# A change to a kernel

A Trainium2 kernel in raw Bass. Each change is traced through the code before it is run; then its result is given, and at the end why.

## The inputs

From the reference program:

~~~python
kernel_name = 'mk_adaln_d1_jaxref_r8_4039b0'
~~~

The reference program's inputs, by name, type and shape:

~~~text
L0_attn_x: float32 [8, 1024, 128]
L0_attn_qkv_w: float32 [128, 384]
L0_attn_qkv_b: float32 [384]
L0_attn_out_w: float32 [128, 128]
L0_attn_out_b: float32 [128]
L0_attn_proj: float32 [16, 8, 64]
L0_ffn_gate_w: float32 [8, 128]
L0_ffn_gate_b: float32 [8]
L0_ffn_expert_bias: float32 [8]
L0_ffn_w1: float32 [8, 128, 512]
L0_ffn_b1: float32 [8, 512]
L0_ffn_w2: float32 [8, 512, 128]
L0_ffn_b2: float32 [8, 128]
L0_c: float32 [8, 128]
L0_wmod: float32 [128, 768]
~~~

## The kernel

This version passes the check below. Parts that the changes do not touch are left out, as marked.

~~~python
from contextlib import ExitStack
import concourse.bass as bass
from concourse import mybir
P = 128
BATCH, SEQ, E = 8, 1024, 128
HEADS, HD, FEAT = 16, 8, 64
EXPERTS, DFF = 8, 512
CHUNKS = DFF // P
COL_B1, COL_B2 = DFF, DFF + CHUNKS
WW = COL_B2 + E
TOKENS = BATCH * SEQ
TILES = TOKENS // P
UNROLL = 4
GROUPS = TILES // UNROLL
PER_BATCH = SEQ // P
PAIRS = HEADS // 2
HW = HD + 1
WIN = 32
VH = 2 * HW
VW = HEADS * VH + 8
PARTS = 3
ROWS2 = 2 * HD
SLOT_A, SLOT_W = (0, 1, 2, 0, 1, 0), (0, 0, 0, 1, 1, 2)
STACK = len(SLOT_A) * ROWS2
SW = PAIRS * VH + 16
REGION = TOKENS + P
RW = 400
COL_X, COL_G, COL_ID = E, 2 * E, 3 * E
FTILES = TILES + EXPERTS
FUNROLL = 8
NOWHERE = 16384.0
EPS_LN, EPS_NORM = 1e-5, 1e-6
BIG = 3.0e38
# ... lines 34 to 39 left out
AX = mybir.AxisListType
def wait(eng, sem, value):
    if isinstance(value, int) and value <= 0:
        return
    eng.wait_ge(sem, value)
def adaln_block(nc, x, qkv_w, qkv_b, out_w, out_b, proj, gate_w, gate_b, expert_bias, w1, b1, w2, b2, c, wmod, out):
    ctx = ExitStack()
    with ctx:
        def sb(name, shape, dt=F32):
            return ctx.enter_context(nc.sbuf_tensor(name, shape, dt))
        def pb(name, shape):
            return ctx.enter_context(nc.psum_tensor(name, shape, F32))
# ... lines 52 to 57 stand in the diff
        earlier = sb("earlier", [P, P], BF16)
        ones = sb("ones", [P, P], BF16)
        batch_sel = sb("batch_sel", [BATCH, BATCH, P])
        iota_i = sb("iota_i", [P, 256], I32)
        tile_no = sb("tile_no", [P, FTILES])
        expert_no = sb("expert_no", [P, EXPERTS])
        expert_rank = sb("expert_rank", [P, EXPERTS])
        region_at = sb("region_at", [P, EXPERTS])
        before = sb("before", [P, EXPERTS, EXPERTS])
        token_no = sb("token_no", [P, TILES])
        row_no = sb("row_no", [P, 1])
        eps_ln = sb("eps_ln", [P, 1])
        lim_hi = sb("lim_hi", [P, GROUPS + 1])
        lim_lo = sb("lim_lo", [P, GROUPS + 1])
        pad_rows = sb("pad_rows", [P, RW])
        wqkv_sb = sb("wqkv_sb", [P, 3 * E])
        qb_col = sb("qb_col", [P, 1])
        kb_col = sb("kb_col", [P, 1])
        vb_row = sb("vb_row", [P, E])
# ... lines 77 to 83 stand in the diff
        eb_row = sb("eb_row", [P, EXPERTS])
        gbias = sb("gbias", [P, EXPERTS])
        w1_sb = sb("w1_sb", [P, EXPERTS, WW])
        w2_sb = sb("w2_sb", [P, EXPERTS, CHUNKS * E])
        c_sb = sb("c_sb", [BATCH, E])
        c_tmp = sb("c_tmp", [BATCH, 3, E])
        cT = sb("cT", [P, BATCH])
        mod_rows = sb("mod_rows", [BATCH, 6, E])
        mod_bc = sb("mod_bc", [P, GROUPS, 3, E])
        saT = sb("saT", [P, BATCH, 2])
        caT = sb("caT", [P, BATCH, 2])
        wo_g = sb("wo_g", [P, GROUPS, E])
        ob_g = sb("ob_g", [P, GROUPS, E])
        x_in = [sb(f"x_in{k}", [P, E]) for k in range(4)]
# ... lines 98 to 100 left out
        vaug = [sb(f"vaug{k}", [P, VW]) for k in range(4)]
        qfT = [sb(f"qfT{k}", [P, PAIRS, P]) for k in range(2)]
        kf_blk = sb("kf_blk", [P, PAIRS, 2, P])
        kf = [sb(f"kf{k}", [P, HEADS * FEAT]) for k in range(2)]
        scoresT = sb("scoresT", [P, HEADS, P])
        split_r = sb("split_r", [P, 2, P])
        parts = [sb(f"parts{k}", [P, PARTS, 2, P], BF16) for k in range(2)]
        stack = [sb(f"stack{k}", [STACK, PAIRS, 2, P], BF16) for k in range(2)]
# ... lines 109 to 115 stand in the diff
        den, o_n, onT = sb("den", [P, 2, HEADS]), sb("o_n", [P, HEADS, HD]), sb("onT", [P, P])
        xg = sb("xg", [P, 4, E])
        stats2, mv2, std2, xn2 = sb("stats2", [P, 6]), sb("mv2", [P, 2]), sb("std2", [P, 2]), sb("xn2", [P, E])
        h_tmp = sb("h_tmp", [P, E])
        stage = [sb(f"stage{k}", [P, RW]) for k in range(4)]
# ... lines 121 to 125 left out
        filled = sb("filled", [P, EXPERTS])
# ... lines 127 to 138 left out
        w1_now = [kf[k][:, 0:WW] for k in range(2)] + [sb(f"w1_now{k}", [P, WW])[:, :] for k in range(2)]
        hidT = [scoresT[:, CHUNKS * k:CHUNKS * k + CHUNKS, :] for k in range(2)]
        y1, y2 = sb("y1", [P, 2, E]), sb("y2", [P, 2, E])
        res = [kf_blk[:, k, 0, :] for k in range(FUNROLL)]
        res_i = [sb(f"res_i{k}", [P, 1], U32) for k in range(FUNROLL)]
        ring = pb("ring", [P, 4, 512])
        o_ps = pb("o_ps", [P, 512])
# ... lines 146 to 152 stand in the diff
            "onT_ready", "onT_done", "proj_ready", "ln2_steps", "std2_done", "xg_done", "h_steps", "payload_done",
            "h2T_ready", "h2T_done", "gate_ready", "gate_steps", "rank_ready", "rank_steps",
# ... lines 155 to 157 left out
        stacked = [s[f"stack{k}"] for k in range(2)]
        x_loaded = [s[f"x_in{k}"] for k in range(4)]
# ... lines 160 to 170 stand in the diff
        def steps(engine, body, first, last):
            lo, hi = 1, GROUPS - 1
            for n in range(first, lo * UNROLL):
                body(n, n // UNROLL, n % UNROLL, lambda k, n=n: 0 <= n + k < TILES)
            with engine.Fori(lo, hi) as i:
                for u in range(UNROLL):
                    body(i * UNROLL + u, i, u, lambda k: True)
            for n in range(hi * UNROLL, last + 1):
                body(n, n // UNROLL, n % UNROLL, lambda k, n=n: 0 <= n + k < TILES)
        def ffn_steps(engine, body):
            last = FTILES // FUNROLL - 1
            for m in range(-3, FUNROLL):
                body(m, m // FUNROLL, m % FUNROLL, lambda k, m=m: 0 <= m + k < FTILES)
            with engine.Fori(1, last) as i:
                for u in range(FUNROLL):
                    body(i * FUNROLL + u, i, u, lambda k: True)
            for m in range(last * FUNROLL, FTILES + 1):
# ... lines 188 to 193 stand in the diff
            return n // 2 + 1 if isinstance(n, int) else 2 * gr + u // 2 + 1
        def settled(eng):
            eng.sem_inc(s["waited"], 1)
        FIRST, LAST = -3, TILES + 2
        block = ctx.enter_context(nc.Block())
        @block.sync
# ... lines 200 to 233 stand in the diff
                    sp.wait_ge(s["ln1_steps"], 4 * n + 4)
                    settled(sp)
                    sp.wait_ge(s["xg_done"], n + 1)
                    settled(sp)
                    sp.dma_start(x_in[u][:, :], x_t[bass.ds(t_now * P, P), :]).then_inc(x_loaded[u], 16)
                if exists(2):
                    t, par = n + 2, u % 2
                    wait(sp, stacked[par], turn2(n, gr, u) * 48)
                    for k, (signal, value) in enumerate((("split_act", 2 * t + 1), ("split_act", 2 * t + 2), ("split_pool", 2 * t + 2))):
                        sp.wait_ge(s[signal], value)
                        if k == 0:
                            settled(sp)
                        sp.dma_start(parts_dram[par, :, k, :, :],
                                     parts[par][:, k, :, :].rearrange("p q t -> p (q t)")).then_inc(s["parts_out"], 16)
                    settled(sp)
                    sp.wait_ge(s["parts_out"], 48 * t + 48)
                    settled(sp)
                    wait(sp, s["kf_ready"], 2 * n + 2)
# ... lines 252 to 257 stand in the diff
                sp.wait_ge(scattered[k], 16 * GROUPS)
            sp.wait_ge(s["pads_out"], 16 * EXPERTS)
            def load_rows(j, u):
                at = sp.value_load(rows_i[0:1, bass.ds(j, 1)], min_val=0, max_val=EXPERTS * REGION - P)
                sp.dma_start(xt[u][:, :], dispatch[bass.ds(at, P), :]).then_inc(xt_loaded[u], 16)
            for u in range(FUNROLL):
                load_rows(u, u)
            with sp.Fori(1, FTILES // FUNROLL) as i:
                for u in range(FUNROLL):
                    sp.wait_ge(s["res_done"], (i - 1) * FUNROLL + u + 1)
                    settled(sp)
                    sp.wait_ge(s["res_i_done"], (i - 1) * FUNROLL + u + 1)
                    settled(sp)
                    load_rows(i * FUNROLL + u, u)
# ... lines 272 to 293 stand in the diff
                            pattern=[[1, P]], channel_multiplier=-1).then_inc(s["pool_consts"], 1)
            g.affine_select(out=batch_sel[:, :, :], in_=batch_sel[:, :, :], compare_op=ALU.not_equal, fill=1.0,
                            base=0, pattern=[[-1, BATCH], [0, P]], channel_multiplier=1).then_inc(s["pool_consts"], 1)
            g.affine_select(out=before[:, :, :], in_=before[:, :, :], compare_op=ALU.is_gt, fill=0.0, base=0,
                            pattern=[[1, EXPERTS], [-1, EXPERTS]], channel_multiplier=0).then_inc(s["pool_consts"], 1)
            g.iota(iota_i[:, 0:FTILES], pattern=[[1, FTILES]], base=0, channel_multiplier=0).then_inc(s["pool_consts"], 1)
            g.iota(iota_i[:, 80:88], pattern=[[-1, EXPERTS]], base=EXPERTS, channel_multiplier=0).then_inc(s["pool_consts"], 1)
            g.iota(iota_i[:, 88:96], pattern=[[REGION, EXPERTS]], base=0, channel_multiplier=0).then_inc(s["pool_consts"], 1)
            g.iota(iota_i[:, 96:97], pattern=[[1, 1]], base=0, channel_multiplier=1).then_inc(s["pool_consts"], 1)
            g.iota(iota_i[:, 128:128 + TILES], pattern=[[P, TILES]], base=0, channel_multiplier=1).then_inc(s["pool_consts"], 1)
            pool.wait_ge(s["dve_setup"], SETUP_DONE)
# ... lines 305 to 310 stand in the diff
                    wait(pool, s["ln2_steps"], 5 * (n - 3) + 1)
                    settled(pool)
                    g.tensor_tensor(xg[:, k, :], x_in[k][:, :], ob_g[:, grp(1), :], ALU.add).then_inc(s["xg_done"], 1)
                if exists(2):
                    t, par = n + 2, u % 2
                    wait(pool, s["split_pool"], 2 * t)
                    pool.wait_ge(s["split_act"], 2 * t + 1)
                    g.tensor_tensor(split_r[:, :, :], qkT[:, par, :, :], parts[par][:, 0, :, :],
                                    ALU.subtract).then_inc(s["split_pool"], 1)
                    pool.wait_ge(s["split_act"], 2 * t + 2)
                    g.tensor_tensor(parts[par][:, 2, :, :], split_r[:, :, :], parts[par][:, 1, :, :],
                                    ALU.subtract).then_inc(s["split_pool"], 1)
                if exists(-1):
                    t, k = n - 1, (u - 1) % 4
                    wait(pool, scattered[k], 16 * grp(-1))
                    settled(pool)
                    g.tensor_copy(stage[k][:, COL_G:COL_G + E], mod_bc[:, grp(-1), 2, :]).then_inc(s["payload_done"], 1)
                    g.tensor_copy(stage[k][:, COL_ID:COL_ID + 1], token_no[:, bass.ds(t, 1)]).then_inc(s["payload_done"], 1)
                    wait(pool, s["h_steps"], 2 * t)
                    pool.wait_ge(s["ln2_steps"], 5 * t + 5)
                    settled(pool)
                    g.tensor_tensor(h_tmp[:, :], xn2[:, :], mod_bc[:, grp(-1), 1, :], ALU.mult).then_inc(s["h_steps"], 1)
                    pool.wait_ge(s["h_steps"], 2 * t + 1)
                    settled(pool)
                    g.tensor_tensor(stage[k][:, 0:E], h_tmp[:, :], mod_bc[:, grp(-1), 0, :],
                                    ALU.add).then_inc(s["h_steps"], 1)
                if exists(-3):
                    t, k = n - 3, (u - 3) % 4
                    pool.wait_ge(s["rank_steps"], 4 * t + 4)
                    pool.wait_ge(s["h_steps"], 2 * t + 2)
                    pool.wait_ge(s["payload_done"], 2 * t + 2)
                    pool.wait_ge(s["ln2_steps"], 5 * t + 1)
                    settled(pool)
                    g.indirect_dma_start(out=dispatch[:, :], out_offset=bass.IndirectOffsetOnAxis(ap=slot_i[k][:, 0:1], axis=0),
                                         in_=stage[k][:, :], in_offset=None).then_inc(scattered[k], 16)
# ... lines 346 to 350 left out
            def finish(j, u, i):
                wait(pool, stored[u], 16 * i)
                pool.wait_ge(s["y_steps"], 3 * j + 3)
                g.tensor_tensor(res[u][:, :], y2[:, u % 2, :], xt[u][:, COL_X:COL_X + E], ALU.add).then_inc(s["res_done"], 1)
# ... lines 355 to 362 left out
            with pool.Fori(1, FTILES // FUNROLL) as i:
                for u in range(FUNROLL):
                    finish(i * FUNROLL + u, u, i)
            for u in range(FUNROLL):
                pool.wait_ge(stored[u], 16 * (FTILES // FUNROLL))
# ... lines 368 to 374 stand in the diff
                    return gr + (u + k) // 4
                if exists(2):
# ... lines 377 to 381 left out
                    a.activation(hT[:, :], m_ps[:, 0:P], ACT.Identity, scale=caT_g(b2_),
                                 bias=saT_g(b2_)).then_inc(s["hT_done"], 1)
                    act.wait_ge(s["qkv_ready"], t + 1)
                    wait(act, s["split_pool"], 2 * n + 1)
                    a.activation(qkT[:, u % 2, 0, :], m_ps[:, 0:P], ACT.Identity, bias=qb_col[:, 0:1]).then_inc(s["qk_done"], 1)
                    a.activation(qkT[:, u % 2, 1, :], m_ps[:, P:2 * P], ACT.Identity, bias=kb_col[:, 0:1]).then_inc(s["qk_done"], 1)
                if exists(2):
                    t, par = n + 2, u % 2
                    wait(act, s["parts_out"], 48 * n + 48)
# ... lines 391 to 399 left out
                base = 2 * (u + 1)
# ... lines 401 to 427 left out
                if exists(0):
                    act.wait_ge(s["o_ready"], n + 1)
                    wait(act, s["oT_ready"], n - 1)
                    a.activation(o_sb[u % 2][:, :], o_ps[:, 0:2 * P], ACT.Copy).then_inc(s["o_copied"], 1)
# ... lines 432 to 438 left out
                if exists(1):
                    t, par = n + 1, (u + 1) % 2
                    wait(act, s["f_ready"], n + 1 - 1)
                    for h in range(2):
                        act.wait_ge(s["kf_ready"], 2 * t + h + 1)
                        a.activation(kf[par][:, 512 * h:512 * h + 512], ring[:, (base + 8 + h) % 4, :],
                                     ACT.Relu).then_inc(s["kf_done"], 1)
            def caT_g(i):
# ... lines 447 to 454 stand in the diff
                if exists(2):
                    act.wait_ge(s["xtT_ready"], m + 3)
                    wait(act, s["hid_ready"], m + 1)
                    a.activation(xtT[:, u % 2, :], m_ps[:, 0:P], ACT.Copy).then_inc(s["xtT_done"], 1)
                if exists(1):
# ... lines 460 to 462 left out
                    for q in range(CHUNKS // 2):
                        a.activation(hidT[k][:, q, :], hid_ps(k, q), ACT.Relu,
                                     bias=w1_now[(u + 1) % 4][:, COL_B1 + q:COL_B1 + q + 1]).then_inc(s["hid_lo_done"], 1)
                if exists(3):
                    wait(act, s["y_steps"], 3 * (m - 1) + 1)
                    settled(act)
                    a.activation(w1_now[(u + 3) % 4], w1_sb[:, e, :], ACT.Copy).then_inc(s["w1_set"], 1)
            act.wait_ge(s["table_steps"], TABLES_DONE)
            act.wait_ge(s["ffn_weights_in"], 16 * N_FFN_LOADS)
            ffn_steps(act, ffn)
        @block.vector
        def _(dve):
            v = nc.vector
            count = [0]
            def setup(ins, chained=True):
                count[0] += 1
# ... lines 479 to 561 stand in the diff
                base = 2 * (u + 1)
                def mask(k):
                    dve.wait_ge(s["s_ready"], 4 * n + k + 1)
                    v.tensor_tensor(scoresT[:, 4 * k:4 * k + 4, :],
                                    ring[:, (base + k) % 4, :].rearrange("p (j t) -> p j t", j=4),
                                    causal[:, None, :].to_broadcast([P, 4, P]), ALU.mult).then_inc(s["s_masked"], 1)
# ... lines 568 to 572 left out
                if exists(3):
                    t, k = n + 3, (u + 3) % 4
                    dve.wait_ge(x_loaded[k], 16 * (grp(3) + 1))
                    v.bn_stats(stats1[:, :], x_in[k][:, :]).then_inc(s["ln1_steps"], 1)
# ... lines 577 to 594 left out
                if exists(-1):
# ... lines 596 to 600 left out
                    v.tensor_scalar(den[:, 0, :].rearrange("p (j h) -> p j h", h=2), sums[:, :, :, HD], EPS_NORM, None, ALU.add).then_inc(s["norm_steps"], 1)
                    dve.wait_ge(s["norm_steps"], 3 * t + 1)
                    v.reciprocal(den[:, 1, :], den[:, 0, :]).then_inc(s["norm_steps"], 1)
                    dve.wait_ge(s["norm_steps"], 3 * t + 2)
                    v.tensor_tensor(o_n[:, :, :].rearrange("p (j h) d -> p j h d", h=2), sums[:, :, :, 0:HD],
                                    den[:, 1, :].rearrange("p (j h) -> p j h", h=2)[:, :, :, None].to_broadcast([P, PAIRS, 2, HD]),
                                    ALU.mult).then_inc(s["norm_steps"], 1)
                if exists(3):
                    t, k, par = n + 3, (u + 3) % 4, (u + 3) % 2
                    dve.wait_ge(s["std1_done"], t + 1)
                    v.reciprocal(std1[:, 1:2], std1[:, 0:1]).then_inc(s["ln1_steps"], 1)
                    dve.wait_ge(s["ln1_steps"], 4 * t + 3)
# ... lines 613 to 618 stand in the diff
                    wait(dve, s["state_steps"], done)
                    wait(dve, s["state_turned"], n)
                    v.tensor_tensor(state_sum[:, :, :], f_ps[:, 0, 0:2 * P].rearrange("p (a f) -> p a f", a=2),
                                    state_sum[:, :, :], ALU.add).then_inc(s["state_steps"], 1)
                    if u == 3:
                        dve.wait_ge(s["state_steps"], done + 1)
                        v.tensor_scalar(state_sum[:, :, :], state_sum[:, :, :], lim_hi[:, bass.ds(gr + 1, 1)],
                                        lim_lo[:, bass.ds(gr + 1, 1)], ALU.min, ALU.max).then_inc(s["state_steps"], 1)
# ... lines 627 to 665 left out
                if exists(-3):
                    t, k = n - 3, (u - 3) % 4
                    v.tensor_tensor_reduce(out=pos_m[:, :], in0=pos[:, :], in1=onehot[:, :], scale=1.0, scalar=0.0,
                                           op0=ALU.mult, op1=ALU.add, accum_out=slot[:, 0:1]).then_inc(s["rank_steps"], 1)
                if exists(-2):
                    t = n - 2
                    dve.wait_ge(s["gate_steps"], 5 * t + 1)
                    v.reduce_max(top[:, :], logits[:, :], AX.X).then_inc(s["gate_steps"], 1)
# ... lines 674 to 678 left out
                if exists(-2):
                    t = n - 2
                    dve.wait_ge(s["gate_steps"], 5 * t + 2)
                    v.scalar_tensor_tensor(out=score[:, :], in0=logits[:, :], scalar=top[:, 0:1], in1=expert_rank[:, :],
                                           op0=ALU.is_equal, op1=ALU.mult).then_inc(s["gate_steps"], 1)
                    dve.wait_ge(s["gate_steps"], 5 * t + 3)
# ... lines 685 to 691 stand in the diff
                ins.then_inc(s["table_steps"], 1)
                dve.wait_ge(s["table_steps"], n_table[0])
            dve.wait_ge(s["rank_steps"], 4 * TILES)
            table(v.tensor_scalar(pad_at[:, :], filled[:, :], row_no[:, 0:1], None, ALU.add))
            assert n_table[0] == PADS_KNOWN
            table(v.tensor_tensor(n_f[:, :], filled[:, :], region_at[:, :], ALU.subtract))
            table(v.tensor_scalar(n_i[:, :], n_f[:, :], float(P - 1), None, ALU.add))
# ... lines 699 to 723 left out
            def ffn(m, gr, u, exists):
# ... lines 725 to 738 left out
                if exists(-1):
                    dve.wait_ge(s["y_steps"], 3 * j + 1)
                    v.tensor_tensor(y2[:, slot_ % 2, :], y1[:, slot_ % 2, :], xt[slot_][:, COL_G:COL_G + E], ALU.mult).then_inc(s["y_steps"], 2)
                if exists(1):
                    relu(3)
                if exists(-1):
                    wait(dve, stored[slot_], 16 * (gr + (u - 1) // FUNROLL))
                    v.tensor_scalar(res_i[slot_][:, :], xt[slot_][:, COL_ID:COL_ID + 1], nowhere[:, bass.ds(j, 1)], None,
                                    ALU.add).then_inc(s["res_i_done"], 1)
            dve.wait_ge(s["ffn_weights_in"], 16 * N_FFN_LOADS)
            ffn_steps(dve, ffn)
        @block.tensor
        def _(pe):
# ... lines 752 to 771 stand in the diff
                    ("oT", -1, [("norm_steps", 3, 3)]),
                    ("onT", -1, [("onT_done", 1, 1)]),
                    ("proj", -1, [("ln2_steps", 5, 1)]),
# ... lines 775 to 793 left out
            def step(n, gr, u, exists):
                def grp(k):
                    return gr + (u + k) // 4
                base = 2 * (u + 1)
# ... lines 798 to 810 left out
                if exists(2):
# ... lines 812 to 814 left out
                    tp(m_ps[:, 0:P], xn1[:, par, :]).then_inc(s["xT_ready"], 1)
# ... lines 816 to 818 left out
                if exists(2):
                    t = n + 2
                    pe.wait_ge(s["hT_done"], t + 1)
# ... lines 822 to 827 stand in the diff
                if exists(-1):
                    small_bank_free("oT", n, exists)
                    pe.wait_ge(s["o_copied"], n)
                    for k in range(2):
                        last = tp(m_ps[:, k * P:(k + 1) * P], o_sb[(u - 1) % 2][:, k * P:(k + 1) * P])
                    last.then_inc(s["oT_ready"], 1)
                def features(signal, k, pos, src):
                    for j in range(4 * k, 4 * k + 4):
# ... lines 836 to 841 stand in the diff
                    for k in range(2):
                        wait(pe, s["s_masked"], 4 * n + k + 1)
                        features("q_ready", k, 4 + k, 0)
                if exists(0):
# ... lines 846 to 848 left out
                    for j in range(PAIRS):
# ... lines 850 to 959 left out
~~~

## The check

Each version is built for the chip and then run in the instruction-level simulator with its race detector on. The run must end, and the outputs must be finite and agree with the reference within bounds. A version can fail by a data race, a semaphore race, a deadlock, NaN or inf, wrong values, a read of memory that it has not written, or a refusal by the build. The simulator fills memory that was never written with NaN and refuses most reads of bytes that still belong to an earlier tile.

## Change 1, to the kernel above

~~~diff
--- before.py
+++ after.py
@@ -52,6 +52,7 @@
         def sem(name):
             return ctx.enter_context(nc.semaphore(name))
         parts_dram = nc.dram_tensor("parts_dram", [2, PAIRS, PARTS, ROWS2, 2 * P], BF16).ap()
+        proj_dram = nc.dram_tensor("proj_dram", [PARTS, PAIRS, ROWS2, P], BF16).ap()
         dispatch = nc.dram_tensor("dispatch", [EXPERTS * REGION, RW], F32).ap()
         ident = sb("ident", [P, P])
         causal = sb("causal", [P, P])
@@ -77,7 +78,11 @@
         ob_row = sb("ob_row", [P, E])
         wo_sb = sb("wo_sb", [P, E])
         proj_st = sb("proj_st", [STACK, PAIRS, P], BF16)
-        slot_of_part = sb("slot_of_part", [STACK, PARTS])
+        proj_nat = sb("proj_nat", [P, 3, FEAT])
+        proj_cut = sb("proj_cut", [P, PARTS, FEAT], BF16)
+        proj_parts = sb("proj_parts", [P, PARTS, P], BF16)
+        head_of_row = sb("head_of_row", [P, HEADS])
+        place = sb("place", [P, 2])
         gw_nat = sb("gw_nat", [EXPERTS, E])
         gwT = sb("gwT", [P, EXPERTS])
         gb_row = sb("gb_row", [P, EXPERTS])
@@ -109,7 +114,6 @@
         wmod_sb = kf[1][:, 0:6 * E]
         mod_raw = kf[0][0:BATCH, 0:6 * E].rearrange("p (k e) -> p k e", k=6)
         mod_tmp = scoresT[0:BATCH, 0:6, :].rearrange("p (a b) e -> p a b e", a=3)
-        proj_f, proj_sum = qfT[0][0:STACK, :, :], qfT[1][0:STACK, :, :]
         state = [sb(f"state{k}", [P, SW]) for k in range(2)]
         state_sum = sb("state_sum", [P, 2, P])
         o_sb = [sb(f"o_sb{k}", [P, 2 * P]) for k in range(2)]
@@ -146,7 +150,7 @@
         f_ps = pb("f_ps", [P, 2, 512])
         m_ps = pb("m_ps", [P, 512])
         s = {n: sem(n) for n in (
-            "waited", "weights_in", "proj_in", "split_act", "split_pool", "parts_out", "stack0", "stack1", "ffn_weights_in", "pool_consts", "dve_setup", "pe_setup", "act_setup", "pool_setup",
+            "waited", "mod_in", "weights_in", "proj_in", "proj_out", "proj_stacked", "spread_ready", "spread_done", "split_act", "split_pool", "parts_out", "stack0", "stack1", "ffn_weights_in", "pool_consts", "dve_setup", "pe_setup", "act_setup", "pool_setup",
             "x_in0", "x_in1", "x_in2", "x_in3", "ln1_steps", "std1_done", "xT_ready", "hT_done", "qkv_ready",
             "qk_done", "v_done", "s_ready", "s_masked", "q_ready", "q_done", "k_ready", "k_lo_done", "k_hi_done",
             "kf_ready", "kf_done", "o_ready", "o_copied", "f_ready", "state_steps", "state_turned", "state_done", "oT_ready", "norm_steps",
@@ -160,11 +164,11 @@
         scattered = [s[f"scat{k}"] for k in range(4)]
         xt_loaded = [s[f"xt{k}"] for k in range(FUNROLL)]
         stored = [s[f"out{k}"] for k in range(FUNROLL)]
-        N_W, N_PROJ = 11, 2 * len(SLOT_A)
-        N_FFN_LOADS = 2 + CHUNKS + EXPERTS
-        SETUP_ZERO = 2
-        SETUP_SILU, SETUP_CT, SETUP_ROWS = 45, 47, 59
-        SETUP_DONE = SETUP_ROWS + 2 + 3 * BATCH
+        POOL_CONSTS = 20
+        N_W = 9
+        N_FFN_LOADS = 4 * EXPERTS
+        SETUP_SILU, SETUP_CT, SETUP_PROJ, SETUP_ROWS, SETUP_DONE = 11, 12, 21, 33, 58
+        SPREAD = {-3: (0, 1), -2: (2, 3, 4), -1: (5, 6, 7)}
         PADS_KNOWN, TABLES_DONE = 1, 22
         x_t = x.rearrange("b (n p) e -> (b n) p e", p=P).rearrange("t p e -> (t p) e")
         out_rows = out.rearrange("b s e -> (b s) e")
@@ -188,6 +192,8 @@
                 body(m, m // FUNROLL, m % FUNROLL, lambda k, m=m: 0 <= m + k < FTILES)
         def y_ps(k):
             return o_ps[:, 0:E] if k == 0 else f_ps[:, 0, 0:E]
+        def spread_ps(b):
+            return (o_ps[:, :], f_ps[:, 0, :], f_ps[:, 1, :])[b % 3]
         def hid_ps(k, q):
             return ring[:, 2 * k + q // 2, (q % 2) * P:(q % 2 + 1) * P]
         def turn2(n, gr, u):
@@ -200,34 +206,38 @@
         def _(sp):
             def load(dst, src, signal):
                 sp.dma_start(dst, src).then_inc(s[signal], 16)
-            load(c_sb[:, :], c, "weights_in")
-            load(wmod_sb[:, :], wmod, "weights_in")
+            def load_x(t):
+                sp.dma_start(x_in[t][:, :], x_t[t * P:(t + 1) * P, :]).then_inc(x_loaded[t], 16)
+            load(c_sb[:, :], c, "mod_in")
+            load(wmod_sb[:, :], wmod, "mod_in")
+            load_x(0)
+            load(proj_nat[:, 0, :], proj.rearrange("h d m -> (h d) m"), "proj_in")
             load(wqkv_sb[:, :], qkv_w, "weights_in")
-            load(wo_sb[:, :], out_w, "weights_in")
             load(gw_nat[:, :], gate_w, "weights_in")
             load(vb_row[:, :], qkv_b[2 * E:3 * E][None, :].to_broadcast([P, E]), "weights_in")
+            with nc.allow_non_contiguous_dma(reason="bias columns"):
+                load(qb_col[:, :], qkv_b[0:E][:, None], "weights_in")
+                load(kb_col[:, :], qkv_b[E:2 * E][:, None], "weights_in")
+            load_x(1)
+            load(wo_sb[:, :], out_w, "weights_in")
             load(ob_row[:, :], out_b[None, :].to_broadcast([P, E]), "weights_in")
             load(gb_row[:, :], gate_b[None, :].to_broadcast([P, EXPERTS]), "weights_in")
             load(eb_row[:, :], expert_bias[None, :].to_broadcast([P, EXPERTS]), "weights_in")
-            with nc.allow_non_contiguous_dma(reason="bias columns"):
-                load(qb_col[:, :], qkv_b[0:E][:, None], "weights_in")
-                load(kb_col[:, :], qkv_b[E:2 * E][:, None], "weights_in")
-            for t in range(4):
-                sp.dma_start(x_in[t][:, :], x_t[t * P:(t + 1) * P, :]).then_inc(x_loaded[t], 16)
-            sp.wait_ge(s["dve_setup"], SETUP_ZERO)
-            for k in range(len(SLOT_A)):
-                for h in range(2):
-                    load(proj_f[k * ROWS2 + h * HD:k * ROWS2 + (h + 1) * HD, :, h * FEAT:(h + 1) * FEAT],
-                         proj.rearrange("(j h) d m -> h d j m", h=2)[h], "proj_in")
-            load(w1_sb[:, :, 0:DFF], w1.rearrange("e d f -> d e f"), "ffn_weights_in")
-            for e in range(EXPERTS):
-                load(w2_sb[:, e, :].rearrange("p (c d) -> p c d", c=CHUNKS),
-                     w2[e, :, :].rearrange("(c p) d -> p c d", p=P), "ffn_weights_in")
-            with nc.allow_non_contiguous_dma(reason="bias columns"):
-                for q in range(CHUNKS):
-                    load(w1_sb[:, :, COL_B1 + q], b1[:, q * P:(q + 1) * P].rearrange("e p -> p e"), "ffn_weights_in")
-            load(w1_sb[:, :, COL_B2:WW], b2.rearrange("e f -> (e f)")[None, :].to_broadcast([P, EXPERTS * E])
-                 .rearrange("p (e f) -> p e f", e=EXPERTS), "ffn_weights_in")
+            load_x(2)
+            load_x(3)
+            sp.wait_ge(s["dve_setup"], SETUP_PROJ)
+            sp.dma_start(proj_dram.rearrange("k j r c -> (j r) k c"), proj_parts[:, :, :]).then_inc(s["proj_out"], 16)
+            sp.wait_ge(s["proj_out"], 16)
+            for k, part in enumerate(SLOT_W):
+                load(proj_st[k * ROWS2:(k + 1) * ROWS2, :, :], proj_dram[part].rearrange("j r c -> r j c"), "proj_stacked")
+            def load_experts(es):
+                for e in es:
+                    load(w1_sb[:, e, 0:DFF], w1[e], "ffn_weights_in")
+                    load(w2_sb[:, e, :].rearrange("p (c d) -> p c d", c=CHUNKS),
+                         w2[e, :, :].rearrange("(c p) d -> p c d", p=P), "ffn_weights_in")
+                    load(w1_sb[:, e, COL_B2:WW], b2[e][None, :].to_broadcast([P, E]), "ffn_weights_in")
+                    with nc.allow_non_contiguous_dma(reason="bias columns"):
+                        load(w1_sb[:, e, COL_B1:COL_B2], b1[e].rearrange("(c p) -> p c", p=P), "ffn_weights_in")
             def step(n, gr, u, exists):
                 t_now = n + 4
                 if exists(4) and not (isinstance(n, int) and t_now < 4):
@@ -252,6 +262,8 @@
                     for rows, first in ((3, 0), (2, 3), (1, 5)):
                         sp.dma_start(stack[par][first * ROWS2:(first + rows) * ROWS2, :, :, :].rearrange("p j q t -> p j (q t)"),
                                      parts_dram[par, :, 0:rows, :, :].rearrange("j k r c -> (k r) j c")).then_inc(stacked[par], 16)
+                if isinstance(n, int) and 0 <= n < UNROLL:
+                    load_experts(range(n * EXPERTS // UNROLL, (n + 1) * EXPERTS // UNROLL))
             steps(sp, step, FIRST, LAST)
             sp.wait_ge(s["table_steps"], TABLES_DONE)
             for k in range(4):
@@ -272,22 +284,21 @@
         @block.gpsimd
         def _(pool):
             g = nc.gpsimd
-            g.memset(slot_of_part[:, :], 1.0).then_inc(s["pool_consts"], 1)
             g.memset(ident[:, :], 0.0).then_inc(s["pool_consts"], 1)
+            g.memset(head_of_row[:, :], 1.0).then_inc(s["pool_consts"], 1)
             g.memset(causal[:, :], 1.0).then_inc(s["pool_consts"], 1)
             g.memset(earlier[:, :], 1.0).then_inc(s["pool_consts"], 1)
             g.memset(batch_sel[:, :, :], 0.0).then_inc(s["pool_consts"], 1)
             g.memset(before[:, :, :], 1.0).then_inc(s["pool_consts"], 1)
             g.memset(ones[:, :], 1.0).then_inc(s["pool_consts"], 1)
             pool.wait_ge(s["pool_consts"], 7)
-            for k, (first, end) in enumerate(((0, 48), (48, 80), (80, 96))):
-                g.affine_select(out=slot_of_part[:, k:k + 1], in_=slot_of_part[:, k:k + 1], compare_op=ALU.is_ge, fill=0.0,
-                                base=-first, pattern=[[0, 1]], channel_multiplier=1).then_inc(s["pool_consts"], 1)
-                pool.wait_ge(s["pool_consts"], 8 + 2 * k)
-                g.affine_select(out=slot_of_part[:, k:k + 1], in_=slot_of_part[:, k:k + 1], compare_op=ALU.is_gt, fill=0.0,
-                                base=end, pattern=[[0, 1]], channel_multiplier=-1).then_inc(s["pool_consts"], 1)
             g.affine_select(out=ident[:, :], in_=ident[:, :], compare_op=ALU.not_equal, fill=1.0, base=0,
                             pattern=[[-1, P]], channel_multiplier=1).then_inc(s["pool_consts"], 1)
+            g.affine_select(out=head_of_row[:, :], in_=head_of_row[:, :], compare_op=ALU.is_ge, fill=0.0,
+                            base=0, pattern=[[-HD, HEADS]], channel_multiplier=1).then_inc(s["pool_consts"], 1)
+            pool.wait_ge(s["pool_consts"], 9)
+            g.affine_select(out=head_of_row[:, :], in_=head_of_row[:, :], compare_op=ALU.is_gt, fill=0.0,
+                            base=HD, pattern=[[HD, HEADS]], channel_multiplier=-1).then_inc(s["pool_consts"], 1)
             g.affine_select(out=causal[:, :], in_=causal[:, :], compare_op=ALU.is_ge, fill=0.0, base=0,
                             pattern=[[1, P]], channel_multiplier=-1).then_inc(s["pool_consts"], 1)
             g.affine_select(out=earlier[:, :], in_=earlier[:, :], compare_op=ALU.is_gt, fill=0.0, base=0,
@@ -305,6 +316,8 @@
             def step(n, gr, u, exists):
                 def grp(k):
                     return gr + (u + k) // 4
+                if isinstance(n, int) and n in (-1, 0):
+                    pool.wait_ge(s["spread_done"], 3 if n == -1 else 3 * BATCH)
                 if exists(1):
                     t, k = n + 1, (u + 1) % 4
                     pool.wait_ge(x_loaded[k], 16 * (grp(1) + 1))
@@ -368,7 +381,7 @@
         @block.scalar
         def _(act):
             a = nc.scalar
-            act.wait_ge(s["weights_in"], 16 * N_W)
+            act.wait_ge(s["mod_in"], 16 * 2)
             a.activation(c_tmp[:, 0, :], c_sb[:, :], ACT.Exp, scale=-1.0).then_inc(s["act_setup"], 1)
             def step(n, gr, u, exists):
                 def grp(k):
@@ -447,8 +460,9 @@
                 return caT[:, :, :].rearrange("p b k -> p (b k)")[:, bass.ds(i, 1)]
             def saT_g(i):
                 return saT[:, :, :].rearrange("p b k -> p (b k)")[:, bass.ds(i, 1)]
+            step(FIRST, -1, 1, lambda k: k == 3)
             act.wait_ge(s["dve_setup"], SETUP_DONE)
-            steps(act, step, FIRST, LAST)
+            steps(act, step, FIRST + 1, LAST)
             def ffn(m, gr, u, exists):
                 if exists(3):
                     e = act.value_load(exps_i[0:1, bass.ds(m + 3, 1)], min_val=0, max_val=EXPERTS - 1)
@@ -479,83 +493,6 @@
                 ins.then_inc(s["dve_setup"], 1)
                 if chained:
                     dve.wait_ge(s["dve_setup"], count[0])
-            for k in range(2):
-                setup(v.memset(qfT[k][:, :, :], 0.0), False)
-            setup(v.memset(kf_blk[:, :, :, :], 0.0), False)
-            setup(v.memset(state_sum[:, :, :], 0.0), False)
-            for k in range(2):
-                setup(v.memset(state[k][:, :], 0.0), False)
-            for k in range(4):
-                setup(v.memset(vaug[k][:, :], 0.0), False)
-                setup(v.memset(stage[k][:, COL_ID:RW], 0.0), False)
-            setup(v.memset(eps_ln[:, :], EPS_LN), False)
-            setup(v.memset(pad_rows[:, :], 0.0), False)
-            setup(v.memset(lim_hi[:, :], BIG), False)
-            setup(v.memset(lim_lo[:, :], -BIG))
-            setup(v.memset(pad_rows[:, COL_ID:COL_ID + 1], float(TOKENS)), False)
-            for k in range(4):
-                setup(v.memset(vaug[k][:, 0:HEADS * VH].rearrange("p (h c) -> p h c", c=VH)[:, :, HD:HW], 1.0), False)
-            setup(v.memset(lim_hi[:, 0:GROUPS:2], 0.0), False)
-            setup(v.memset(lim_lo[:, 0:GROUPS:2], 0.0))
-            dve.wait_ge(s["pool_consts"], 23)
-            setup(v.tensor_copy(tile_no[:, :], iota_i[:, 0:FTILES]), False)
-            setup(v.tensor_copy(expert_no[:, :], iota_i[:, 0:EXPERTS]), False)
-            setup(v.tensor_copy(expert_rank[:, :], iota_i[:, 80:88]), False)
-            setup(v.tensor_copy(region_at[:, :], iota_i[:, 88:96]), False)
-            setup(v.tensor_copy(filled[:, :], iota_i[:, 88:96]), False)
-            setup(v.tensor_copy(row_no[:, :], iota_i[:, 96:97]), False)
-            setup(v.tensor_copy(token_no[:, :], iota_i[:, 128:128 + TILES]), False)
-            dve.wait_ge(s["proj_in"], 16 * N_PROJ)
-            setup(v.tensor_copy(proj_st[:, :, :], proj_f))
-            setup(v.tensor_tensor(proj_f, proj_f, proj_st[:, :, :], ALU.subtract), False)
-            setup(v.tensor_scalar(proj_sum, proj_st[:, :, :], slot_of_part[:, 0:1], None, ALU.mult))
-            for k in (1, 2):
-                setup(v.tensor_copy(proj_st[:, :, :], proj_f))
-                if k == 1:
-                    setup(v.tensor_tensor(proj_f, proj_f, proj_st[:, :, :], ALU.subtract), False)
-                setup(v.scalar_tensor_tensor(out=proj_sum, in0=proj_st[:, :, :], scalar=slot_of_part[:, k:k + 1],
-                                             in1=proj_sum, op0=ALU.mult, op1=ALU.add))
-            setup(v.tensor_copy(proj_st[:, :, :], proj_sum))
-            dve.wait_ge(s["act_setup"], 1)
-            setup(v.tensor_tensor(gbias[:, :], gb_row[:, :], eb_row[:, :], ALU.add), False)
-            setup(v.tensor_scalar(c_tmp[:, 1, :], c_tmp[:, 0, :], 1.0, None, ALU.add))
-            setup(v.reciprocal(c_tmp[:, 2, :], c_tmp[:, 1, :]))
-            setup(v.tensor_tensor(c_sb[:, :], c_sb[:, :], c_tmp[:, 2, :], ALU.mult))
-            assert count[0] == SETUP_SILU, count[0]
-            dve.wait_ge(s["pe_setup"], 2)
-            setup(v.tensor_copy(cT[:, :], m_ps[:, 0:BATCH]), False)
-            setup(v.tensor_copy(gwT[:, :], m_ps[:, 8:8 + EXPERTS]))
-            assert count[0] == SETUP_CT, count[0]
-            dve.wait_ge(s["pe_setup"], 4)
-            setup(v.tensor_copy(mod_raw[:, 0:3, :], ring[0:BATCH, 0, 0:384].rearrange("p (k e) -> p k e", k=3)), False)
-            setup(v.tensor_copy(mod_raw[:, 3:6, :], ring[0:BATCH, 1, 0:384].rearrange("p (k e) -> p k e", k=3)))
-            gates = mod_raw[:, 2:6:3, :]
-            setup(v.tensor_scalar(mod_tmp[:, 0, :, :], gates, -1.0, None, ALU.mult))
-            setup(v.tensor_tensor(mod_tmp[:, 1, :, :], mod_tmp[:, 0, :, :], gates, ALU.max))
-            setup(v.tensor_scalar(mod_tmp[:, 0, :, :], mod_tmp[:, 1, :, :], 0.25, None, ALU.max))
-            setup(v.tensor_scalar(mod_tmp[:, 1, :, :], gates, 0.0, 2.0, ALU.is_ge, ALU.mult))
-            setup(v.tensor_scalar(mod_tmp[:, 2, :, :], mod_tmp[:, 1, :, :], -1.0, None, ALU.add))
-            setup(v.tensor_tensor(mod_rows[:, 0:4:3, :], mod_tmp[:, 0, :, :], mod_tmp[:, 2, :, :], ALU.mult), False)
-            setup(v.tensor_copy(mod_rows[:, 1, :], mod_raw[:, 3, :]), False)
-            setup(v.tensor_scalar(mod_rows[:, 2, :], mod_raw[:, 4, :], 1.0, None, ALU.add), False)
-            setup(v.tensor_copy(mod_rows[:, 4, :], mod_raw[:, 0, :]), False)
-            setup(v.tensor_scalar(mod_rows[:, 5, :], mod_raw[:, 1, :], 1.0, None, ALU.add))
-            assert count[0] == SETUP_ROWS, count[0]
-            dve.wait_ge(s["pe_setup"], 5)
-            setup(v.tensor_copy(saT[:, :, :], m_ps[:, 16:24][:, :, None].to_broadcast([P, BATCH, 2])), False)
-            setup(v.tensor_copy(caT[:, :, :], m_ps[:, 24:32][:, :, None].to_broadcast([P, BATCH, 2])), False)
-            for b in range(BATCH):
-                dve.wait_ge(s["pe_setup"], 6 + b)
-                two = slice(2 * b, 2 * b + 2)
-                rows = ring[:, b % 4, :]
-                setup(v.tensor_tensor(wo_g[:, two, :], rows[:, None, 0:E].to_broadcast([P, 2, E]),
-                                      wo_sb[:, None, :].to_broadcast([P, 2, E]), ALU.mult), False)
-                setup(v.tensor_tensor(ob_g[:, two, :], rows[:, None, 0:E].to_broadcast([P, 2, E]),
-                                      ob_row[:, None, :].to_broadcast([P, 2, E]), ALU.mult), False)
-                setup(v.tensor_copy(mod_bc[:, two, :, :].rearrange("p g k e -> p g (k e)"),
-                                    rows[:, None, E:4 * E].to_broadcast([P, 2, 3 * E])), False)
-            dve.wait_ge(s["dve_setup"], count[0])
-            assert count[0] == SETUP_DONE, count[0]
             def step(n, gr, u, exists):
                 def grp(k):
                     return gr + (u + k) // 4
@@ -613,6 +550,8 @@
                     wait(dve, s["xT_ready"], n + 3 - 1)
                     v.tensor_scalar(xn1[:, par, :], x_in[k][:, :], mv1[:, 0:1], std1[:, 1:2],
                                     ALU.subtract, ALU.mult).then_inc(s["ln1_steps"], 1)
+                if isinstance(n, int) and FIRST < n < 0:
+                    spread(n)
                 if exists(0):
                     done = 5 * gr + u
                     dve.wait_ge(s["f_ready"], n + 1)
@@ -685,7 +624,83 @@
                     v.reduce_max(best[:, :], score[:, :], AX.X).then_inc(s["gate_steps"], 1)
                     dve.wait_ge(s["gate_steps"], 5 * t + 4)
                     v.tensor_scalar(onehot[:, :], expert_rank[:, :], best[:, 0:1], None, ALU.is_equal).then_inc(s["gate_steps"], 1)
-            steps(dve, step, FIRST, LAST)
+            setup(v.memset(eps_ln[:, :], EPS_LN), False)
+            setup(v.memset(state_sum[:, :, :], 0.0), False)
+            for k in range(2):
+                setup(v.memset(state[k][:, :], 0.0), False)
+            for k in range(4):
+                setup(v.memset(vaug[k][:, :], 0.0), k == 3)
+            dve.wait_ge(s["act_setup"], 1)
+            setup(v.tensor_scalar(c_tmp[:, 1, :], c_tmp[:, 0, :], 1.0, None, ALU.add))
+            setup(v.reciprocal(c_tmp[:, 2, :], c_tmp[:, 1, :]))
+            setup(v.tensor_tensor(c_sb[:, :], c_sb[:, :], c_tmp[:, 2, :], ALU.mult))
+            assert count[0] == SETUP_SILU, count[0]
+            dve.wait_ge(s["pe_setup"], 1)
+            setup(v.tensor_copy(cT[:, :], m_ps[:, 0:BATCH]))
+            assert count[0] == SETUP_CT, count[0]
+            dve.wait_ge(s["pool_consts"], POOL_CONSTS)
+            dve.wait_ge(s["proj_in"], 16)
+            setup(v.reduce_sum(place[:, :], head_of_row[:, :].rearrange("p (j h) -> p h j", h=2), AX.X), False)
+            for k in range(PARTS):
+                setup(v.tensor_copy(proj_cut[:, k, :], proj_nat[:, k, :]))
+                if k < PARTS - 1:
+                    setup(v.tensor_tensor(proj_nat[:, k + 1, :], proj_nat[:, k, :], proj_cut[:, k, :], ALU.subtract))
+            setup(v.memset(kf_blk[:, :, :, :], 0.0), False)
+            for h in range(2):
+                setup(v.tensor_scalar(proj_parts[:, :, FEAT * h:FEAT * h + FEAT], proj_cut[:, :, :], place[:, h:h + 1], None,
+                                      ALU.mult), h == 1)
+            assert count[0] == SETUP_PROJ, count[0]
+            step(FIRST, -1, 1, lambda k: k == 3)
+            dve.wait_ge(s["pe_setup"], 3)
+            setup(v.tensor_copy(mod_raw[:, 0:3, :], ring[0:BATCH, 0, 0:384].rearrange("p (k e) -> p k e", k=3)), False)
+            setup(v.tensor_copy(mod_raw[:, 3:6, :], ring[0:BATCH, 1, 0:384].rearrange("p (k e) -> p k e", k=3)))
+            gates = mod_raw[:, 2:6:3, :]
+            setup(v.tensor_scalar(mod_tmp[:, 0, :, :], gates, -1.0, None, ALU.mult))
+            setup(v.tensor_tensor(mod_tmp[:, 1, :, :], mod_tmp[:, 0, :, :], gates, ALU.max))
+            setup(v.tensor_scalar(mod_tmp[:, 0, :, :], mod_tmp[:, 1, :, :], 0.25, None, ALU.max))
+            setup(v.tensor_scalar(mod_tmp[:, 1, :, :], gates, 0.0, 2.0, ALU.is_ge, ALU.mult))
+            setup(v.tensor_scalar(mod_tmp[:, 2, :, :], mod_tmp[:, 1, :, :], -1.0, None, ALU.add))
+            setup(v.tensor_tensor(mod_rows[:, 0:4:3, :], mod_tmp[:, 0, :, :], mod_tmp[:, 2, :, :], ALU.mult), False)
+            setup(v.tensor_copy(mod_rows[:, 1, :], mod_raw[:, 3, :]), False)
+            setup(v.tensor_scalar(mod_rows[:, 2, :], mod_raw[:, 4, :], 1.0, None, ALU.add), False)
+            setup(v.tensor_copy(mod_rows[:, 4, :], mod_raw[:, 0, :]), False)
+            setup(v.tensor_scalar(mod_rows[:, 5, :], mod_raw[:, 1, :], 1.0, None, ALU.add))
+            assert count[0] == SETUP_ROWS, count[0]
+            for k in range(4):
+                setup(v.memset(vaug[k][:, 0:HEADS * VH].rearrange("p (h c) -> p h c", c=VH)[:, :, HD:HW], 1.0), False)
+                setup(v.memset(stage[k][:, COL_ID:RW], 0.0), False)
+            setup(v.memset(pad_rows[:, :], 0.0), False)
+            setup(v.memset(lim_hi[:, :], BIG), False)
+            setup(v.memset(lim_lo[:, :], -BIG))
+            setup(v.memset(pad_rows[:, COL_ID:COL_ID + 1], float(TOKENS)), False)
+            setup(v.memset(lim_hi[:, 0:GROUPS:2], 0.0), False)
+            setup(v.memset(lim_lo[:, 0:GROUPS:2], 0.0), False)
+            setup(v.tensor_copy(tile_no[:, :], iota_i[:, 0:FTILES]), False)
+            setup(v.tensor_copy(expert_no[:, :], iota_i[:, 0:EXPERTS]), False)
+            setup(v.tensor_copy(expert_rank[:, :], iota_i[:, 80:88]), False)
+            setup(v.tensor_copy(region_at[:, :], iota_i[:, 88:96]), False)
+            setup(v.tensor_copy(filled[:, :], iota_i[:, 88:96]), False)
+            setup(v.tensor_copy(row_no[:, :], iota_i[:, 96:97]), False)
+            setup(v.tensor_copy(token_no[:, :], iota_i[:, 128:128 + TILES]), False)
+            dve.wait_ge(s["weights_in"], 16 * N_W)
+            setup(v.tensor_tensor(gbias[:, :], gb_row[:, :], eb_row[:, :], ALU.add), False)
+            dve.wait_ge(s["pe_setup"], 4)
+            setup(v.tensor_copy(gwT[:, :], m_ps[:, 8:8 + EXPERTS]), False)
+            setup(v.tensor_copy(saT[:, :, :], m_ps[:, 16:24][:, :, None].to_broadcast([P, BATCH, 2])), False)
+            setup(v.tensor_copy(caT[:, :, :], m_ps[:, 24:32][:, :, None].to_broadcast([P, BATCH, 2])))
+            assert count[0] == SETUP_DONE, count[0]
+            def spread(n):
+                for b in SPREAD[n]:
+                    dve.wait_ge(s["spread_ready"], b + 1)
+                    two, rows = slice(2 * b, 2 * b + 2), spread_ps(b)
+                    v.tensor_tensor(ob_g[:, two, :], rows[:, None, 0:E].to_broadcast([P, 2, E]),
+                                    ob_row[:, None, :].to_broadcast([P, 2, E]), ALU.mult).then_inc(s["spread_done"], 1)
+                    v.tensor_tensor(wo_g[:, two, :], rows[:, None, 0:E].to_broadcast([P, 2, E]),
+                                    wo_sb[:, None, :].to_broadcast([P, 2, E]), ALU.mult).then_inc(s["spread_done"], 1)
+                    v.tensor_copy(mod_bc[:, two, :, :].rearrange("p g k e -> p g (k e)"),
+                                  rows[:, None, E:4 * E].to_broadcast([P, 2, 3 * E])).then_inc(s["spread_done"], 1)
+            spread(FIRST)
+            steps(dve, step, FIRST + 1, LAST)
             n_table = [0]
             def table(ins):
                 n_table[0] += 1
@@ -752,20 +767,22 @@
             mm = nc.tensor.matmul
             def tp(dst, src, n_part=P):
                 return nc.tensor.transpose(dst, src, ident[0:n_part, 0:n_part])
-            pe.wait_ge(s["pool_consts"], 23)
+            pe.wait_ge(s["pool_consts"], POOL_CONSTS)
             pe.wait_ge(s["dve_setup"], SETUP_SILU)
             tp(m_ps[:, 0:BATCH], c_sb[:, :], BATCH).then_inc(s["pe_setup"], 1)
-            tp(m_ps[:, 8:8 + EXPERTS], gw_nat[:, :], EXPERTS).then_inc(s["pe_setup"], 1)
             pe.wait_ge(s["dve_setup"], SETUP_CT)
             for k in range(2):
                 mm(ring[0:BATCH, k, 0:384], cT[:, :], wmod_sb[:, 384 * k:384 * k + 384], start=True, stop=True).then_inc(s["pe_setup"], 1)
+            pe.wait_ge(s["weights_in"], 16 * N_W)
+            tp(m_ps[:, 8:8 + EXPERTS], gw_nat[:, :], EXPERTS)
             pe.wait_ge(s["dve_setup"], SETUP_ROWS)
             tp(m_ps[:, 16:24], mod_rows[:, 4, :], BATCH)
             tp(m_ps[:, 24:32], mod_rows[:, 5, :], BATCH).then_inc(s["pe_setup"], 1)
-            for b in range(BATCH):
-                if b >= 4:
-                    pe.wait_ge(s["dve_setup"], SETUP_ROWS + 2 + 3 * (b - 3))
-                mm(ring[:, b % 4, :], batch_sel[:, b, :], mod_rows[:, 0:4, :], start=True, stop=True).then_inc(s["pe_setup"], 1)
+            def spread(n):
+                for b in SPREAD[n]:
+                    wait(pe, s["spread_done"], 3 * (b - 2))
+                    mm(spread_ps(b), batch_sel[:, b, :], mod_rows[:, 0:4, :], start=True, stop=True).then_inc(s["spread_ready"], 1)
+            spread(FIRST)
             pe.wait_ge(s["dve_setup"], SETUP_DONE)
             USES = [("xT", 2, [("hT_done", 1, 1)]),
                     ("qkv", 2, [("qk_done", 2, 2), ("v_done", 1, 1)]),
@@ -822,6 +839,8 @@
                     mm(m_ps[:, 0:P], wqkv_sb[:, 0:E], hT[:, :], start=True, stop=True)
                     mm(m_ps[:, P:2 * P], wqkv_sb[:, E:2 * E], hT[:, :], start=True, stop=True)
                     mm(m_ps[:, 2 * P:3 * P], hT[:, :], wqkv_sb[:, 2 * E:3 * E], start=True, stop=True).then_inc(s["qkv_ready"], 1)
+                if isinstance(n, int) and FIRST < n < 0:
+                    spread(n)
                 if exists(0):
                     scores(2, 2, 4)
                     scores(3)
@@ -836,6 +855,10 @@
                         last = mm(ring[:, (base + pos) % 4, P * (j % 4):P * (j % 4) + P], proj_st[:, j, :],
                                   stack[(u + 1) % 2][:, j, src, :], start=True, stop=True)
                     last.then_inc(s[signal], 1)
+                if isinstance(n, int) and n == -1:
+                    pe.wait_ge(s["proj_stacked"], 16 * len(SLOT_W))
+                if isinstance(n, int) and n == 0:
+                    pe.wait_ge(s["spread_done"], 3 * BATCH)
                 if exists(1):
                     t = n + 1
                     pe.wait_ge(stacked[(u + 1) % 2], 48 * turn2(n + 1, gr, u + 1))
~~~

### Trace

1. Hunks in order.
- Tensors: `proj_dram` added in DRAM. `slot_of_part` goes. `proj_nat`, `proj_cut`, `proj_parts`, `head_of_row` and `place` come. The views `proj_f`, `proj_sum` over `qfT` go.
- Semaphores: `mod_in`, `proj_out`, `proj_stacked`, `spread_ready`, `spread_done` added.
- Constants: `POOL_CONSTS = 20`, `N_W = 9`, `N_FFN_LOADS = 4 * EXPERTS`, new `SETUP_*`, `SPREAD`; `spread_ps` over `o_ps` and the two banks of `f_ps`.
- sync: loads reordered, projection bounced through DRAM, expert loads issued in steps 0 to 3.
- gpsimd: one memset exchanged, six selects replaced by two; a wait on `spread_done` at n = -1 and 0.
- scalar: starts on `mod_in`; a partial step for FIRST before `SETUP_DONE`.
- vector: setup moved below `step` and rewritten; `spread` added.
- - tensor: waits on `POOL_CONSTS`; setup transposes reordered; `spread` added; two new waits in `step`, before the features.

2. Space and build. Per partition the growth is 768 (`proj_nat`) + 384 (`proj_cut`) + 768 (`proj_parts`) + 64 + 8 bytes, less 12 for `slot_of_part`, so about 2 KB. The total cannot be formed from the printed lines. PSUM allocation is unchanged. The source view `"k j r c -> (j r) k c"` merges j (stride ROWS2*P) with r (stride P), which is legal, and 8*16 = 128 rows match `proj_parts`.

3. Does the vector setup count match its asserts, which would otherwise stop the build? `eps_ln` 1, `state_sum` 2, `state` 3 and 4, `vaug` 5 to 8, SiLU chain 9 to 11: `SETUP_SILU` 11. `cT` is 12. `place` 13, the cut loop 14 to 18, `kf_blk` 19, two multiplies 20 and 21: `SETUP_PROJ` 21. `mod_raw` 22 and 23, `mod_tmp` 24 to 28, `mod_rows` 29 to 33: `SETUP_ROWS` 33. Eight more give 41, then pad and limits 42 to 47, seven copies 54, `gbias` 55, `gwT`, `saT`, `caT` 58. Every assert holds.

4. DMA counts. `weights_in` gets wqkv, gw_nat, vb, qb, kb, wo, ob, gb, eb: 9, equal to `N_W`. `mod_in` gets 2, `proj_in` 1, `proj_stacked` 6 = `len(SLOT_W)`. `ffn_weights_in` gets four per expert, 32, and `range(n * EXPERTS // UNROLL, ...)` covers two experts in each of n = 0 to 3. All agree.

5. Does `pool_consts` reach 20? First the old code, as calibration. Memsets: slot_of_part, ident, causal, earlier, batch_sel, before, ones, 7. The loop of three trips with two selects, 6, giving 13. Selects on ident, causal, earlier, batch_sel, before, 5, giving 18. Iotas at 0:FTILES, 80:88, 88:96, 96:97 and 128:, 5, giving 23. The old waits asked for 23, exactly the total.

6. The new code. Memsets: ident, head_of_row, causal, earlier, batch_sel, before, ones, 7, so `pool.wait_ge(s["pool_consts"], 7)` passes. Select on ident 8, first select on head_of_row 9, so `pool.wait_ge(s["pool_consts"], 9)` passes. Second select on head_of_row 10, causal 11, earlier 12, batch_sel 13, before 14. The five iotas give 15, 16, 17, 18, 19. The next Pool instruction is `pool.wait_ge(s["dve_setup"], SETUP_DONE)`. Equivalently, 23 loses six selects and gains two: 19. `POOL_CONSTS = 20` is one above.

7. Can some other increment bring the twentieth? Between the first memset and the wait on `dve_setup` every gpsimd line is printed, here or in the diff. The lines left out on that engine sit after this wait. The old exact match at 23 gives no sign of an increment elsewhere. The printed lines of the other engines contain only waits on this semaphore.

8. Who waits for 20? On tensor the very first instruction is `pe.wait_ge(s["pool_consts"], POOL_CONSTS)`, ahead of the transpose of `c_sb` that makes `pe_setup` 1. Tensor stops there with 19 < 20.

9. Vector runs its memsets, waits for `act_setup` 1, which scalar provides after `mod_in` reaches 32, and does 9 to 11. Then `dve.wait_ge(s["pe_setup"], 1)` waits for tensor's first transpose, which never issues. `dve_setup` stays at 11. Even past it, vector's own wait on `POOL_CONSTS` would stop it.

10. gpsimd waits for `dve_setup` 58, sync for 21 at `sp.wait_ge(s["dve_setup"], SETUP_PROJ)`, and scalar enters its partial step, whose normalisation work depends on vector's statistics; some of those lines are left out, and afterwards it needs 58 regardless. No engine can move.

11. Could a fault be reported before the stop? The Exp on `c_sb` follows `act.wait_ge(s["mod_in"], 16 * 2)`, covering both loads on that semaphore; a full total means both landed. The SiLU write of `c_sb` follows `act_setup` 1. Vector's memsets touch disjoint tensors. The second select on `head_of_row` follows the wait at 9, which needs all the earlier Pool increments, matching the Trainium skill's GPSIMD engine page, where consecutive Pool instructions are no barrier between cores unless the completion semaphore is awaited. The x loads and weight loads have separate destinations. None of these fails before the hang.

12. The remaining places, briefly. `spread_ps` cycles three banks, and `3 * (b - 2)` waits for the reads of b - 3 to finish: b = 3 waits 3, b = 7 waits 15. The last total is 24 = `3 * BATCH`, awaited on tensor at n = 0 before `f_ps` could serve again. `proj_st` is fully written by six 16-row pieces, and tensor waits for 96 before the first `features` at n = -1. `mod_raw` lies in `kf[0]`; its readers finish before `SETUP_DONE`, which scalar awaits before its `kf` writes. These orders look sound, but none is reached.

13. Weighing: the shortfall of one in `pool_consts` is certain on every schedule and met during setup, since tensor's first wait demands 20 of a semaphore that ends at 19. The kernel is expected to hang there, with vector, gpsimd, sync and scalar stuck behind it.

Verdict before the run: it deadlocks (chance of passing: 3 in 100).

### Result

The version deadlocked.

~~~text
DeadlockException: Deadlock detected!
simulate(): machine quiescent with 7 timeline(s) still parked — deadlock:
  The program has branches, so an instruction said to be still to come may never run.
  Core 0: PE is stuck at I-4627 (EventSemaphore, just before kernel.py:769): pool_consts (Sem114) is 19 and must be >= 20. Everything found on this core that adds to it has run; PL I-809 (Iota, kernel.py:314) is the last in program order.
  Core 0: DVE is stuck at I-2919 (TensorCopy, kernel.py:639): pe_setup (Sem116) is 0 and must be >= 1. PE I-4628 (Matmult, kernel.py:769) would add 1, but comes 1 instruction after I-4627, where PE is stuck; 3 more instructions would add to it.
  Core 0: SP is stuck at I-69 (DMACopy, kernel.py:229): dve_setup (Sem115) is 11 and must be >= 21. DVE I-2919 (TensorCopy, kernel.py:639) would add 1, but DVE is stuck at it; 46 more instructions would add to it.
  Core 0: ACT is stuck at I-1564 (Activation, kernel.py:408): ln1_steps (Sem123) is 0 and must be >= 2. DVE I-2939 (BNStats, kernel.py:513) would add 1, but comes 12 instructions after I-2919, where DVE is stuck; 47 more instructions would add to it.
  Core 0: PL is stuck at I-811 (EventSemaphore, just before kernel.py:331): dve_setup (Sem115) is 11 and must be >= 58. DVE I-2919 (TensorCopy, kernel.py:639) would add 1, but DVE is stuck at it; 46 more instructions would add to it.
~~~

## Trying a fix

Steps 6 to 8 found it: `pool_consts (Sem114) is 19 and must be >= 20`, with the Iota at line 314 last, is `POOL_CONSTS = 20` set one above 7 + 7 + 5. Both users, tensor and vector, take the constant, so correcting it mends both waits.

~~~diff
--- before.py
+++ after.py
@@ -165,5 +165,5 @@
         xt_loaded = [s[f"xt{k}"] for k in range(FUNROLL)]
         stored = [s[f"out{k}"] for k in range(FUNROLL)]
-        POOL_CONSTS = 20
+        POOL_CONSTS = 19
         N_W = 9
         N_FFN_LOADS = 4 * EXPERTS
~~~

Tensor's first wait and vector's later one now ask for the full total of 19, so every memset, select and iota is still covered and setup can move on. The edit adds no instruction and no space. The risk is a second fault that the stop hid: the spread through `o_ps` and `f_ps`, the projection's path through DRAM or a left-out line. The printed counts for these agree, so a pass is likely. Chance of passing: 88 in 100.

The patched version passed the check.

The run shows that both waits on `pool_consts` are met at 19, the full total by the count in step 6, and that no second fault stood behind the stop in the simulator; the patched version was not run on a chip. The patch cures the fault: both waits still cover every memset, select and iota of the Pool setup. It gives up no overlap and no part of the change. Both readers take the constant, so no other place needs mending.

## Why change 1 failed

A `wait_ge` above the total of all increments never passes; the rule comes from the code and the message. Before the change both waits carried the literal 23, exactly the number of increments the Pool setup then made, and that equality protected them. A chip would hang too: the debugging page of the Trainium skill names an unsatisfiable semaphore wait as a usual cause (not run).

The trace in hindsight. The forecast of a deadlock was right. Steps 5, 6 and 7 decided it, and they hold. Step 10 foresaw where SP, Pool and ACT would be held; its account of ACT partly rested on left-out lines, and the message names `ln1_steps`. Step 2 has one slip: it calls the rearranged `proj_dram` the source view, but it is the first argument of `sp.dma_start` and so the destination, with `proj_parts` as the source; the strides and the row count it gives are right, and the forecast does not rest on it. That the failing version reached the simulator already shows that the build accepts the space step 2 could not add up. The pass of the patched version supports, in the simulator only, the orders step 12 called sound for `spread_ps`, `proj_st` and `mod_raw`.

To carry over. When a change removes or adds instructions that increment a semaphore, or changes the count that a wait asks for, literal or named, recount every increment that can arrive without the wait having passed, on any engine, and compare the total with that count. A count above the total hangs; a count below it can let the wait pass before all the work it should cover is done.
